# A change to a kernel

A Trainium2 kernel in raw Bass. Each change is traced through the code before it is run; then its result is given, and at the end why.

## The inputs

From the reference program:

~~~python
kernel_name = 'mk_vit_tower_d1_tok_img1024_r4_64fd41'
~~~

The reference program's inputs, by name, type and shape:

~~~text
x: float32 [4, 5, 128, 128]
L0_tok_W: float32 [320, 256]
L0_tok_gamma: float32 [256]
L0_attn_ln_w: float32 [256]
L0_attn_ln_b: float32 [256]
L0_attn_W_qkv: float32 [256, 768]
L0_attn_b_qkv: float32 [768]
L0_attn_W_proj: float32 [256, 256]
L0_attn_b_proj: float32 [256]
L0_ffn_router_w: float32 [256, 8]
L0_ffn_w_in: float32 [8, 256, 256]
L0_ffn_b_in: float32 [8, 256]
L0_ffn_w_out: float32 [8, 256, 256]
L0_ffn_b_out: float32 [8, 256]
~~~

## The kernel

This version passes the check below. Parts that the changes do not touch are left out, as marked.

~~~python
from contextlib import ExitStack
import concourse.bass as bass
from concourse import mybir
F32 = mybir.dt.float32
F32R = mybir.dt.float32r
BF16 = mybir.dt.bfloat16
U32 = mybir.dt.uint32
ALU = mybir.AluOpType
ACT = mybir.ActivationFunctionType
AX = mybir.AxisListType.X
P = 128
B, N, D, H, DH, E = 4, 256, 256, 16, 16, 8
NT = N // P
NC = D // P
KF = 107
NF = 3
EPS = 1e-5
SCALE = DH ** -0.5
Q_PIECE = [0, 0, 1, 1, 0, 2]
K_PIECE = [0, 1, 0, 1, 2, 0]
SLOTS = len(Q_PIECE)
MROW = SLOTS * DH
KSC = MROW + 3
BY_SWDGE = ((1, 0), (1, 2), (1, 5))
G = 4
def build(nc, xT, w_tok, w_attn, w_in, w_out, columns, row_params, b_out, out):
    with ExitStack() as ctx:
        def sb(name, shape, dt=F32):
            return ctx.enter_context(nc.sbuf_tensor(name, shape, dt))
        def sem(name):
            return ctx.enter_context(nc.semaphore(name))
        bank = [ctx.enter_context(nc.psum_tensor(f"bank{i}", [P, 512], F32)) for i in range(8)]
        ps_s, ps_t, ps_l1 = bank[0:2], bank[2:4], bank[4:6]
        ps_l2, ps_x = bank[6], bank[7]
        cols = sb("cols", [P, P + E + 2 * NC + 4 + E * NC])
        at = [0]
        def columns_of(n):
            at[0] += n
            return cols[:, at[0] - n:at[0]]
# ... lines 40 to 54 left out
        OV, OP, OR = 4 * P, 4 * P + D, 4 * P + 2 * D
# ... lines 56 to 59 left out
        wi_lo = sb("wi_lo", [P, E, NC, D], F32R)
        wo_hi = sb("wo_hi", [P, E, NC, D], F32R)
        wo_lo = sb("wo_lo", [P, E, NC, D], F32R)
        stage_o = sb("stage_o", [P, E * NC * D])
# ... lines 64 to 66 left out
        def part(a):
            used[0] += a * D
            return stage_o[:, used[0] - a * D:used[0]].rearrange("p (a n) -> p a n", a=a)
        oT, weighted = part(G), part(NT)
        acc, g = [part(NT), part(NT)], [part(NC), part(NC)]
        lgT, gateT = part(1)[0:E, 0, :], part(1)[0:E, 0, :]
        o_n = oT[:, 0:NT, :]
# ... lines 74 to 92 left out
        m_piece = [sb(f"m_piece{i}", [P, NT, 3, H // 2], BF16) for i in range(2)]
        m_rem = sb("m_rem", [P, NT, H // 2])
        m_row = sb("m_row", [3 * H // 2, N], BF16)
        o_rs = sb("o_rs", [P, NT, H])
        oT_hi, oT_lo = sb("oT_hi", [P, NC, N], F32R), sb("oT_lo", [P, NC, N], F32R)
        x2T_hi, x2T_lo = ([sb(f"x2T_{n}{i}", [P, NC, N], F32R) for i in range(2)] for n in ("hi", "lo"))
        lg_max = sb("lg_max", [P, NT])
        ex = sb("ex", [P, NT, E])
        ex_sum = sb("ex_sum", [P, NT])
        ex_rs = sb("ex_rs", [P, NT])
        pr = sb("pr", [P, NT, E])
        top_p = sb("top_p", [P, NT, 8])
        top_i = sb("top_i", [P, NT, 8], U32)
        top_f = sb("top_f", [P, NT, 8])
        gate_a, gate_b = sb("gate_a", [P, NT, E]), sb("gate_b", [P, NT, E])
        gate = [sb(f"gate{i}", [P, NT, E]) for i in range(2)]
        g_hi, g_lo = ([sb(f"g_{n}{i}", [P, NC, N], F32R) for i in range(2)] for n in ("hi", "lo"))
        d_x = sem("d_x")
        d_wt, d_wa, d_wi, d_wo, d_out = sem("d_wt"), sem("d_wa"), sem("d_wi"), sem("d_wo"), sem("d_out")
        d_cols, d_rowp, d_bo = sem("d_cols"), sem("d_rowp"), sem("d_bo")
        d_stack, d_stack_pool = sem("d_stack"), sem("d_stack_pool")
        d_m = [sem(f"d_m{i}") for i in range(2)]
        dve_own, s_xlo, s_wt, s_wa = sem("dve_own"), sem("s_xlo"), sem("s_wt"), sem("s_wa")
        s_half = sem("s_half")
        s_mv, s_zn, s_vaug, s_max, s_mp, s_h1 = sem("s_mv"), sem("s_zn"), sem("s_vaug"), sem("s_max"), sem("s_mp"), sem("s_h1")
        s_resid, s_on, s_otlo, s_x2, s_x2lo = sem("s_resid"), sem("s_on"), sem("s_otlo"), sem("s_x2"), sem("s_x2lo")
        s_lgmax, s_gate, s_gateT, s_accini, s_acc = sem("s_lgmax"), sem("s_gate"), sem("s_gateT"), sem("s_accini"), sem("s_acc")
        s_znhi, s_znlo = sem("s_znhi"), sem("s_znlo")
        s_tok, s_znTp, s_qkp, s_vp = sem("s_tok"), sem("s_znTp"), sem("s_qkp"), sem("s_vp")
        s_S, s_mT, s_ST, s_pv = sem("s_S"), sem("s_mT"), sem("s_ST"), sem("s_pv")
        s_oTp, s_onTp, s_proj, s_x2Tp = sem("s_oTp"), sem("s_onTp"), sem("s_proj"), sem("s_x2Tp")
        s_lgTp, s_lgp, s_gTp, s_bo = sem("s_lgTp"), sem("s_lgp"), sem("s_gTp"), sem("s_bo")
        s_l1, s_l2 = sem("s_l1"), sem("s_l2")
        s_wahi, s_wihi, s_wohi = sem("s_wahi"), sem("s_wihi"), sem("s_wohi")
        s_znT, s_p0, s_qkf, s_exp = sem("s_znT"), sem("s_p0"), sem("s_qkf"), sem("s_exp")
        s_oT, s_othi, s_x2hi, s_lgT, s_ex = sem("s_oT"), sem("s_othi"), sem("s_x2hi"), sem("s_lgT"), sem("s_ex")
        s_mrow, s_identb, s_warm = sem("s_mrow"), sem("s_identb"), sem("s_warm")
        s_gelu, s_ghi, s_weighted = sem("s_gelu"), sem("s_ghi"), sem("s_weighted")
        pool_own, s_ones, s_nhalf, s_rstd = sem("pool_own"), sem("s_ones"), sem("s_nhalf"), sem("s_rstd")
        s_wilo, s_wolo, s_glo = sem("s_wilo"), sem("s_wolo"), sem("s_glo")
        s_rem, s_p1, s_p2 = ([sem(f"s_{n}{i}") for i in range(2)] for n in ("rem", "p1_", "p2_"))
        def stacked(images):
            return 16 * (2 * SLOTS * images - len(BY_SWDGE))
        out_v = out.rearrange("b (t p) d -> b p t d", p=P)
        def half(bk, i):
            return bk[:, i * N:(i + 1) * N]
        def both(bk):
            return bk[:, :].rearrange("p (t n) -> p t n", n=N)
        def two(i):
            return slice(2 * i, 2 * i + 2)
        def ps_tok(b):
            return ps_l2 if b == 1 else ps_x
        def ps_qk(b, i):
            return {(0, 1): ps_l1[0], (1, 0): ps_l2}.get((b, i), ps_x)
        def ps_v(b):
            return {0: ps_l1[1], 1: ps_l2}.get(b, ps_x)
        def ps_pv(b, i):
            return (ps_s if b else ps_l1)[i]
        def ps_expert(b, e):
            return ps_x if b == B - 1 and e % 2 else ps_l2
        def slot(st, s):
            return st[s * DH:(s + 1) * DH, :, :].rearrange("d (h m) n -> d h (m n)", m=2)
        block = ctx.enter_context(nc.Block())
        @block.sync
        def _(sp):
            def load_x(b):
                if b >= 1:
                    sp.wait_ge(s_xlo, b)
                sp.dma_start(x_raw[:], xT[:, :, b * N:(b + 1) * N]).then_inc(d_x, 16)
            def stack(b):
                if b >= 1:
                    sp.wait_ge(s_ST, H * b)
                for i, (st, table) in enumerate(((q_st, Q_PIECE), (k_st, K_PIECE))):
                    for pc in range(3):
                        if pc == 0:
                            sp.wait_ge(s_p0, 2 * b + i + 1)
                        else:
                            sp.wait_ge((s_p1, s_p2)[pc - 1][i], b + 1)
                        for s in range(SLOTS):
                            if table[s] == pc and not (b == 0 and (i, s) in BY_SWDGE):
                                sp.dma_start(slot(st, s), piece[pc][:, two(i), :]).then_inc(d_stack, 16)
            def max_rows(b, hh):
                sp.wait_ge(s_mrow, 2 * b + hh + 1)
                sp.dma_start(q_st[MROW:KSC, hh * 8:hh * 8 + 8, :], m_row[:]).then_inc(d_m[hh], 16)
            sp.dma_start(wt_raw, w_tok).then_inc(d_wt, 16)
            load_x(0)
            sp.dma_start(stage_a[:], w_attn).then_inc(d_wa, 16)
            sp.dma_start(stage_i[:], w_in).then_inc(d_wi, 16)
            load_x(1)
            sp.wait_ge(s_wt, 1)
            sp.dma_start(wo_raw, w_out).then_inc(d_wo, 16)
            load_x(2)
            stack(0)
            for t in range(B + 1):
                if t < B:
                    for hh in range(2):
                        max_rows(t, hh)
                if t + 1 < B:
                    stack(t + 1)
                if t + 3 < B:
                    load_x(t + 3)
                if t >= 1:
                    sp.wait_ge(s_acc, E * t)
                    sp.dma_start(out_v[t - 1], acc[(t - 1) % 2][:]).then_inc(d_out, 16)
            sp.wait_ge(d_out, 16 * B)
        @block.gpsimd
        def _(pool):
            n_own = [0]
            def link(ins):
                n_own[0] += 1
                ins.then_inc(pool_own, 1)
                pool.wait_ge(pool_own, n_own[0])
            def rsqrt(k):
                pool.wait_ge(s_mv, k + 1)
                link(pool.tensor_scalar(var_eps[:], mv[:, :, 1], EPS, None, ALU.add))
                pool.tensor_tensor(rstd[:], var_eps[:], nhalf[:], ALU.pow).then_inc(s_rstd, 1)
            def g_low(b, e):
                k = E * b + e
                pool.wait_ge(s_gelu, k + 1)
                pool.wait_ge(s_ghi, k + 1)
                if k >= 2:
                    pool.wait_ge(s_l2, k - 1)
                pool.tensor_tensor(g_lo[e % 2][:], g[e % 2][:], g_hi[e % 2][:].bitcast(F32), ALU.subtract).then_inc(s_glo, 1)
            def add_weighted(b, e):
                n_weighted[0] += 1
                pool.wait_ge(s_weighted, n_weighted[0])
                if e == 0:
                    pool.wait_ge(s_accini, b + 1)
                else:
                    pool.wait_ge(s_acc, E * b + e)
                pool.tensor_tensor(acc[b % 2][:], weighted[:], acc[b % 2][:], ALU.add).then_inc(s_acc, 1)
            def wi_low(experts, last=False):
                ins = pool.tensor_tensor(wi_lo[:, experts], wi_raw[:, experts], wi_hi[:, experts].bitcast(F32), ALU.subtract)
                if last:
                    ins.then_inc(s_wilo, 1)
            def wo_low():
                pool.tensor_tensor(wo_lo[:], wo_raw, wo_hi[:].bitcast(F32), ALU.subtract).then_inc(s_wolo, 1)
            n_weighted = [0]
            pool.memset(nhalf[:], -0.5).then_inc(s_nhalf, 1)
# ... lines 232 to 241 left out
            for i, s in BY_SWDGE:
                pc = (Q_PIECE, K_PIECE)[i][s]
                if pc == 0:
                    pool.wait_ge(s_p0, i + 1)
                else:
                    pool.wait_ge((s_p1, s_p2)[pc - 1][i], 1)
                pool.dma_start(slot((q_st, k_st)[i], s), piece[pc][:, two(i), :]).then_inc(d_stack_pool, 16)
            rsqrt(ln_index(1, 1))
            rsqrt(ln_index(1, 2))
            wi_low(slice(4, E), last=True)
            pool.wait_ge(s_wohi, 1)
            wo_low()
            for t in range(B + 1):
                now, front, moe = t < B, 1 <= t < B - 1, t >= 1
                if moe:
                    g_low(t - 1, 0)
                if t >= 2:
                    add_weighted(t - 2, 7)
                if moe:
                    g_low(t - 1, 1)
                    add_weighted(t - 1, 0)
                    g_low(t - 1, 2)
                    add_weighted(t - 1, 1)
                    g_low(t - 1, 3)
                if front:
                    for i in range(3):
                        rsqrt(ln_index(t + 1, i))
                if moe:
                    g_low(t - 1, 4)
                    g_low(t - 1, 5)
                if now:
                    rsqrt(ln_index(t, 3))
                if moe:
                    g_low(t - 1, 6)
                    g_low(t - 1, 7)
        @block.scalar
        def _(act):
            act.dma_start(cols[:], columns).then_inc(d_cols, 16)
            act.dma_start(rowp[:], row_params.partition_broadcast(P)).then_inc(d_rowp, 16)
            act.dma_start(bo[:], b_out).then_inc(d_bo, 16)
            def znT_out(b):
                act.wait_ge(s_znTp, b + 1)
                if b == 0:
                    act.wait_ge(d_cols, 16)
                if b >= 1:
                    act.wait_ge(s_znlo, b)
                    act.wait_ge(s_znhi, b)
                act.activation(znT[:, 0, :], half(ps_tok(b), 0), ACT.Identity, bias=lnb[:, 0:1], scale=lnw[:, 0:1])
                act.activation(znT[:, 1, :], half(ps_tok(b), 1), ACT.Identity, bias=lnb[:, 1:2],
                               scale=lnw[:, 1:2]).then_inc(s_znT, 1)
            def qk_out(b, i):
                act.wait_ge(s_qkp, 2 * b + i + 1)
                if b >= 1:
                    act.wait_ge(d_stack, stacked(b))
                    act.wait_ge(s_rem[i], b)
                for m in range(2):
                    last = act.activation(piece[0][:, 2 * i + m, :], half(ps_qk(b, i), m), ACT.Identity,
                                          bias=bqk[:, 2 * i + m:2 * i + m + 1])
                last.then_inc(s_p0, 1)
                for m in range(2):
                    last = act.activation(qk[:, 2 * i + m, :], half(ps_qk(b, i), m), ACT.Identity,
                                          bias=bqk[:, 2 * i + m:2 * i + m + 1])
                last.then_inc(s_qkf, 1)
            n_warm = [0]
            def load_table(func):
                if n_warm[0]:
                    act.wait_ge(s_warm, n_warm[0])
                else:
                    act.wait_ge(s_nhalf, 1)
                n_warm[0] += 1
                act.activation(warm[:], nhalf[:, 0:1], func).then_inc(s_warm, 1)
            def max_rows_out(b, hh):
                k = 2 * b + hh
                act.wait_ge(s_mT, k + 1)
                if k >= 1:
                    act.wait_ge(d_m[(k - 1) % 2], 16 * ((k - 1) // 2 + 1))
                act.activation(m_row[:], ps_x[0:3 * H // 2, 0:N], ACT.Copy).then_inc(s_mrow, 1)
            def exp(b, h):
                act.wait_ge(s_ST, H * b + h + 1)
                if b == 0 and h == 0:
                    act.wait_ge(s_wilo, 1)
                if H * b + h >= 2 * G:
                    act.wait_ge(s_pv, (H * b + h - 2 * G) // G + 1)
                act.activation(probs[:, h % (2 * G), :, :], both(ps_t[h % 2]), ACT.Exp, scale=SCALE).then_inc(s_exp, 1)
            def o_out(b):
                act.wait_ge(s_pv, G * (b + 1))
                if b == 0:
                    act.wait_ge(s_wolo, 1)
                if b >= 1:
                    act.wait_ge(s_onTp, b)
                for i in range(2):
                    last = act.activation(oT[:, 2 * i:2 * i + 2, :], both(ps_pv(b, i)), ACT.Copy)
                last.then_inc(s_oT, 1)
            def oT_high(b):
                act.wait_ge(s_onTp, b + 1)
                if b >= 1:
                    act.wait_ge(s_proj, b)
                act.activation(oT_hi[:], both(ps_s[0]), ACT.Copy).then_inc(s_othi, 1)
            def x2T_high(b):
                act.wait_ge(s_x2Tp, b + 1)
                if b >= 2:
                    act.wait_ge(s_l1, E * (b - 1))
                act.activation(x2T_hi[b % 2][:], both(ps_t[0]), ACT.Copy).then_inc(s_x2hi, 1)
            def logits(b):
                act.wait_ge(s_lgTp, b + 1)
                if b >= 1:
                    act.wait_ge(s_lgp, b)
                act.activation(lgT, ps_t[1][0:E, 0:N], ACT.Copy).then_inc(s_lgT, 1)
            def logits_exp(b):
                act.wait_ge(s_lgmax, b + 1)
                for tt in range(NT):
                    last = act.activation(ex[:, tt, :], ps_t[0][:, tt * E:(tt + 1) * E], ACT.Exp, bias=lg_max[:, tt:tt + 1])
                last.then_inc(s_ex, 1)
            def gelu(b, e):
                k = E * b + e
                act.wait_ge(s_l1, k + 1)
                if k >= 2:
                    act.wait_ge(s_glo, k - 1)
                for hc in range(NC):
                    last = act.activation(g[e % 2][:, hc, :], half(ps_l1[e % 2], hc), ACT.Gelu_apprx_tanh,
                                          bias=bin_[:, e, hc:hc + 1])
                last.then_inc(s_gelu, 1)
                act.wait_ge(s_gelu, k + 1)
                if k >= 2:
                    act.wait_ge(s_l2, k - 1)
                act.activation(g_hi[e % 2][:], g[e % 2][:], ACT.Copy).then_inc(s_ghi, 1)
            def weigh(b, e):
                act.wait_ge(s_l2, E * b + e + 1)
                if e == 0:
                    act.wait_ge(s_gate, b + 1)
                if b > 0 or e > 0:
                    act.wait_ge(s_acc, E * b + e)
                for tt in range(NT):
                    last = act.activation(weighted[:, tt, :], half(ps_expert(b, e), tt), ACT.Copy,
                                          scale=gate[b % 2][:, tt, e:e + 1])
                last.then_inc(s_weighted, 1)
            act.wait_ge(d_wa, 16)
            act.activation(wa_hi[:, :, 0:OR + E], wa_raw, ACT.Copy).then_inc(s_wahi, 1)
# ... lines 380 to 384 left out
            act.wait_ge(d_wo, 16)
            act.activation(wo_hi[:], wo_raw, ACT.Copy).then_inc(s_wohi, 1)
            qk_out(0, 0)
            qk_out(0, 1)
# ... lines 389 to 441 left out
        def _(dve):
            n_own = [0]
            def link(ins):
                n_own[0] += 1
                ins.then_inc(dve_own, 1)
                dve.wait_ge(dve_own, n_own[0])
            def moments(src, k, meanwhile=None):
                for tt in range(NT):
                    ins = dve.bn_stats(stats[:, tt, :], src[:, tt, :])
                link(ins)
                if k >= 1:
                    dve.wait_ge(s_rstd, k)
                for tt in range(NT):
                    ins = dve.bn_aggr(mv[:, tt, :], stats[:, tt, :])
                ins.then_inc(s_mv, 1)
                if meanwhile:
                    meanwhile()
                dve.wait_ge(s_rstd, k + 1)
            def normed(dst, src):
                for tt in range(NT):
                    ins = dve.tensor_scalar(dst[:, tt, :], src[:, tt, :], mv[:, tt, 0:1], rstd[:, tt:tt + 1],
                                            ALU.subtract, ALU.mult)
                return ins
            def split_x(b):
                dve.wait_ge(d_x, 16 * (b + 1))
                if b >= 1:
                    dve.wait_ge(s_tok, b)
                link(dve.tensor_copy(x_hi[:], x_raw[:]))
                dve.tensor_tensor(x_lo[:], x_raw[:], x_hi[:].bitcast(F32), ALU.subtract).then_inc(s_xlo, 1)
            def wa_low(cols_, chunk):
                dve.wait_ge(s_wahi, 1)
                dve.tensor_tensor(wa_lo[:, chunk, cols_], wa_raw[:, chunk, cols_], wa_hi[:, chunk, cols_].bitcast(F32),
                                  ALU.subtract).then_inc(s_wa, 1)
            def first_norm(b, meanwhile=None):
                dve.wait_ge(s_tok, b + 1)
                tok = both(ps_tok(b))
                moments(tok, ln_index(b, 0), meanwhile)
                link(normed(z, tok))
                if b == 0:
                    dve.wait_ge(d_rowp, 16)
                for tt in range(NT):
                    ins = dve.tensor_tensor(h0[:, tt, :], z[:, tt, :], gam, ALU.mult)
                link(ins)
            def later_norms(b, meanwhile=(None, None)):
                moments(h0, ln_index(b, 1), meanwhile[0])
                link(normed(z, h0))
                moments(z, ln_index(b, 2), meanwhile[1])
                if b >= 1:
                    dve.wait_ge(s_znTp, b)
                if b >= 2:
                    dve.wait_ge(s_x2Tp, b - 1)
                normed(zn, z).then_inc(s_zn, 1)
            def residual(b):
                dve.wait_ge(s_zn, b + 1)
                link(dve.tensor_tensor(z[:], z[:], h0[:], ALU.add))
                for tt in range(NT):
                    ins = dve.tensor_tensor(resid[b % 2][:, tt, :], z[:, tt, :], bp, ALU.add)
                ins.then_inc(s_resid, 1)
                dve.wait_ge(s_resid, b + 1)
            def zn_split(b):
                dve.wait_ge(s_znT, b + 1)
                if b >= 1:
                    dve.wait_ge(s_vp, b)
                dve.tensor_copy(znT_hi[:], znT[:]).then_inc(s_znhi, 1)
                dve.wait_ge(s_znhi, b + 1)
                dve.tensor_tensor(znT_lo[:], znT[:], znT_hi[:].bitcast(F32), ALU.subtract).then_inc(s_znlo, 1)
            def pieces(b, i):
                dve.wait_ge(s_p0, 2 * b + i + 1)
# ... lines 510 to 512 left out
                dve.tensor_tensor(qk_r[:, two(i), :], qk[:, two(i), :], piece[0][:, two(i), :],
                                  ALU.subtract).then_inc(s_rem[i], 1)
                dve.wait_ge(s_rem[i], b + 1)
                if b >= 1:
# ... lines 517 to 519 left out
                dve.tensor_tensor(piece[2][:, two(i), :], qk_r[:, two(i), :], piece[1][:, two(i), :],
                                  ALU.subtract).then_inc(s_p2[i], 1)
            def second_qk_out(i):
                dve.wait_ge(s_qkp, 2 + i + 1)
                dve.wait_ge(d_stack, stacked(1))
                for dst, done in ((piece[0], s_p0), (qk, s_qkf)):
                    for m in range(2):
                        ins = dve.tensor_scalar(dst[:, 2 * i + m, :], half(ps_qk(1, i), m),
                                                bqk[:, 2 * i + m:2 * i + m + 1], None, ALU.add)
                    ins.then_inc(done, 1)
            def v_out(b):
                dve.wait_ge(s_vp, b + 1)
                if b == 0:
                    dve.wait_ge(s_ones, 2)
                    dve.wait_ge(d_rowp, 16)
                if b >= 1:
                    dve.wait_ge(s_pv, G * b)
                for tt in range(NT):
                    ins = dve.tensor_tensor(v_aug[:, tt, :, 0:DH],
                                            half(ps_v(b), tt).rearrange("p (h d) -> p h d", d=DH),
                                            bv.rearrange("p (h d) -> p h d", d=DH), ALU.add)
                ins.then_inc(s_vaug, 1)
            def head_max(b, h):
                dve.wait_ge(s_S, H * b + h + 1)
                dve.tensor_reduce(neg_max[:, :, h], both(ps_s[h % 2]), AX, ALU.max, negate=True).then_inc(s_max, 1)
            def max_piece(b, hh, i):
                k = 2 * b + hh
                whole, pc = neg_max[:, :, 8 * hh:8 * hh + 8], m_piece[hh]
                if i == 0:
                    dve.wait_ge(s_max, H * b + 8 * hh + 8)
                    if b >= 1:
                        dve.wait_ge(s_mT, k - 1)
                    ins = dve.tensor_copy(pc[:, :, 0, :], whole)
                else:
                    dve.wait_ge(s_mp, 4 * k + i)
                if i == 1:
                    ins = dve.tensor_tensor(m_rem[:], whole, pc[:, :, 0, :], ALU.subtract)
                if i == 2:
                    ins = dve.tensor_copy(pc[:, :, 1, :], m_rem[:])
                if i == 3:
                    ins = dve.tensor_tensor(pc[:, :, 2, :], m_rem[:], pc[:, :, 1, :], ALU.subtract)
                ins.then_inc(s_mp, 1)
            def add_expert(b, e):
                k = E * b + e
                dve.wait_ge(s_l2, k + 1)
                a = acc[b % 2]
                if e == 0:
                    dve.wait_ge(s_accini, b + 1)
                else:
                    dve.wait_ge(s_acc, k)
                for tt in range(NT):
                    ins = dve.scalar_tensor_tensor(out=a[:, tt, :], in0=half(ps_expert(b, e), tt), scalar=gate[b % 2][:, tt, e:e + 1],
                                                   in1=a[:, tt, :], op0=ALU.mult, op1=ALU.add)
                ins.then_inc(s_acc, 1)
            def normalise(b):
                dve.wait_ge(s_oTp, b + 1)
                heads = [ps_t[tt][:, :].rearrange("p (h d) -> p h d", d=2 * DH) for tt in range(NT)]
                for tt in range(NT):
                    ins = dve.reciprocal(o_rs[:, tt, :], heads[tt][:, :, DH])
                link(ins)
                for tt in range(NT):
                    ins = dve.tensor_tensor(o_n[:, tt, :].rearrange("p (h d) -> p h d", d=DH), heads[tt][:, :, 0:DH],
                                            o_rs[:, tt, :].unsqueeze(2).to_broadcast([P, H, DH]), ALU.mult)
                ins.then_inc(s_on, 1)
            def oT_low(b):
                dve.wait_ge(s_othi, b + 1)
                dve.tensor_tensor(oT_lo[:], both(ps_s[0]), oT_hi[:].bitcast(F32), ALU.subtract).then_inc(s_otlo, 1)
            def attn_out(b, meanwhile):
                h1 = acc[b % 2]
                dve.wait_ge(s_proj, b + 1)
                if b >= 2:
                    dve.wait_ge(d_out, 16 * (b - 1))
                dve.tensor_tensor(h1[:], both(ps_s[1]), resid[b % 2][:], ALU.add).then_inc(s_h1, 1)
                dve.wait_ge(s_h1, b + 1)
                moments(h1, ln_index(b, 3), meanwhile)
                dve.wait_ge(s_znTp, min(b + 2, B))
                if b >= 1:
                    dve.wait_ge(s_x2Tp, b)
                normed(x2, h1).then_inc(s_x2, 1)
            def x2T_low(b):
                dve.wait_ge(s_x2hi, b + 1)
                dve.tensor_tensor(x2T_lo[b % 2][:], both(ps_t[0]), x2T_hi[b % 2][:].bitcast(F32),
                                  ALU.subtract).then_inc(s_x2lo, 1)
            def logits_max(b):
                dve.wait_ge(s_lgp, b + 1)
                lg = ps_t[0][:, 0:NT * E].rearrange("p (t e) -> p t e", e=E)
                dve.tensor_reduce(lg_max[:], lg, AX, ALU.max, negate=True).then_inc(s_lgmax, 1)
            def gates(b):
                dve.wait_ge(s_ex, b + 1)
                link(dve.tensor_reduce(ex_sum[:], ex[:], AX, ALU.add))
                link(dve.reciprocal(ex_rs[:], ex_sum[:]))
                link(dve.tensor_tensor(pr[:], ex[:], ex_rs[:].unsqueeze(2).to_broadcast([P, NT, E]), ALU.mult))
                for tt in range(NT):
                    ins = dve.max(top_p[:, tt, :], pr[:, tt, :])
# ... lines 614 to 620 left out
                for tt in range(NT):
                    for i, dst in enumerate((gate_a, gate_b)):
                        ins = dve.tensor_scalar(dst[:, tt, :], iota, top_f[:, tt, i:i + 1], top_p[:, tt, i:i + 1],
                                                ALU.is_equal, ALU.mult)
                link(ins)
                dve.tensor_tensor(gate[b % 2][:], gate_a[:], gate_b[:], ALU.add).then_inc(s_gate, 1)
            def gates_transposed(b):
                dve.wait_ge(s_gTp, b + 1)
                dve.tensor_copy(gateT, ps_t[1][0:E, 0:N]).then_inc(s_gateT, 1)
            def first_acc(b):
                dve.wait_ge(s_bo, b + 1)
                dve.tensor_tensor(acc[b % 2][:], both(ps_t[0]), acc[b % 2][:], ALU.add).then_inc(s_accini, 1)
            dve.wait_ge(d_wt, 16)
            dve.tensor_copy(wt_hi[:], wt_raw[:]).then_inc(s_half, 1)
            dve.wait_ge(d_x, 16)
            dve.tensor_copy(x_hi[:], x_raw[:]).then_inc(s_half, 1)
            dve.wait_ge(s_half, 2)
            dve.tensor_tensor(wt_lo[:], wt_raw[:], wt_hi[:].bitcast(F32), ALU.subtract).then_inc(s_wt, 1)
            dve.tensor_tensor(x_lo[:], x_raw[:], x_hi[:].bitcast(F32), ALU.subtract).then_inc(s_xlo, 1)
            link(dve.memset(wa_hi[:, :, OR + E:OR + P].bitcast(F32), 0.0))
            link(dve.memset(wa_lo[:, :, OR + E:OR + P].bitcast(F32), 0.0))
# ... lines 642 to 651 left out
            for t in range(B + 1):
                now, front, moe = t < B, 1 <= t < B - 1, t >= 1
                def heads(h, t=t):
                    if t == 1:
                        h = h + 8 if h < 8 else H
                    if t < B and h < H:
                        head_max(t, h)
                        head_max(t, h + 1)
# ... lines 660 to 671 left out
                for i in range(4):
                    if now and t != 1:
                        max_piece(t, 0, i)
                    if t < B and t != 1:
                        head_max(t, 8 + i)
                heads(12)
# ... lines 678 to 681 left out
                if moe:
                    add_expert(t - 1, 2)
                if front:
                    first_norm(t + 1)
# ... lines 686 to 693 left out
                if t + 2 < B:
                    split_x(t + 2)
                if t == 0:
                    v_out(1)
                if now:
                    normalise(t)
                if moe:
                    add_expert(t - 1, 3)
                if front:
                    zn_split(t + 1)
                if now:
                    oT_low(t)
                if moe:
                    add_expert(t - 1, 4)
                if now:
                    attn_out(t, (lambda b=t + 1: pieces(b, 0)) if front else (lambda: head_max(1, 0)) if t == 0 else None)
                if t == 0:
                    head_max(1, 1)
                if moe:
                    add_expert(t - 1, 5)
                if front:
                    pieces(t + 1, 1)
                if now:
                    x2T_low(t)
                if t == 0:
                    head_max(1, 2)
                    head_max(1, 3)
                if moe:
                    add_expert(t - 1, 6)
                if front:
                    v_out(t + 1)
                if now:
                    logits_max(t)
                if t == 0:
                    head_max(1, 4)
                if now:
                    gates(t)
                if t == 0:
                    for h in range(5, 8):
                        head_max(1, h)
            add_expert(B - 1, 7)
        @block.tensor
        def _(pe):
            def product(o, pairs):
                for i, (w, x) in enumerate(pairs):
                    mm = pe.matmul(o, w, x, start=(i == 0), stop=(i == len(pairs) - 1))
                return mm
            def three(w_hi, w_lo, x_hi_, x_lo_):
                return [(w_hi, x_hi_), (w_lo, x_hi_), (w_hi, x_lo_)]
            def tok(b):
                if b == 0:
                    pe.wait_ge(s_half, 2)
                else:
                    pe.wait_ge(s_xlo, b + 1)
                if b >= 2:
                    pe.wait_ge(s_mrow, 2 * b)
                for tt in range(NT):
                    c = slice(tt * P, (tt + 1) * P)
                    for i, (x, w) in enumerate(((x_hi, wt_hi), (x_hi, wt_lo), (x_lo, wt_hi))):
                        if b == 0 and tt == 0 and i == 1:
                            pe.wait_ge(s_wt, 1)
                        if b == 0 and tt == 0 and i == 2:
                            pe.wait_ge(s_xlo, 1)
                        for c3 in range(NF):
                            mm = pe.matmul(half(ps_tok(b), tt), x[:, c3, c], w[:, c3, :],
                                           start=(i + c3 == 0), stop=(i == 2 and c3 == NF - 1))
                mm.then_inc(s_tok, 1)
            def zn_transposes(b):
                pe.wait_ge(s_zn, b + 1)
                if b == 0:
                    pe.wait_ge(d_cols, 16)
                for c in range(NC):
                    for tt in range(NT):
                        mm = pe.transpose(ps_tok(b)[:, c * N + tt * P:c * N + (tt + 1) * P],
                                          zn[:, tt, c * P:(c + 1) * P], ident)
                mm.then_inc(s_znTp, 1)
            def qk_product(b, i):
                if i == 0:
                    pe.wait_ge(s_znhi, b + 1)
                    pe.wait_ge(s_znlo, b + 1)
                    if b == 0:
                        pe.wait_ge(s_wa, 2)
# ... lines 776 to 779 left out
                for m in range(2):
                    cs = slice((2 * i + m) * P, (2 * i + m + 1) * P)
                    mm = product(half(ps_qk(b, i), m), [
                        pr for c in range(NC)
                        for pr in three(wa_hi[:, c, cs], wa_lo[:, c, cs], znT_hi[:, c, :], znT_lo[:, c, :])])
                mm.then_inc(s_qkp, 1)
            def v_product(b):
# ... lines 787 to 792 left out
                for tt in range(NT):
                    t_ = slice(tt * P, (tt + 1) * P)
                    mm = product(half(ps_v(b), tt), [
                        pr for c in range(NC)
                        for pr in three(znT_hi[:, c, t_], znT_lo[:, c, t_], wa_hi[:, c, OV:OP], wa_lo[:, c, OV:OP])])
                mm.then_inc(s_vp, 1)
            def scores(b, h):
# ... lines 800 to 807 left out
                for tt in range(NT):
                    mm = pe.matmul(half(ps_s[h % 2], tt), q_st[0:MROW, h, tt * P:(tt + 1) * P],
                                   k_st[0:MROW, h, :], start=True, stop=True)
                mm.then_inc(s_S, 1)
            def max_transposes(b, hh):
# ... lines 813 to 817 left out
                elif b < 2:
                    pe.wait_ge(s_qkf, 3 * b + 1)
                else:
                    pe.wait_ge(s_vaug, b + 1)
                for tt in range(NT):
                    mm = pe.matmul(ps_x[0:3 * H // 2, tt * P:(tt + 1) * P],
                                   m_piece[hh][:, tt, :, :].rearrange("p r h -> p (r h)"), ident_b[:],
                                   start=True, stop=True)
# ... lines 826 to 839 left out
            def pv(b, gr):
                pe.wait_ge(s_exp, H * b + G * (gr + 1))
                if gr == 0:
                    pe.wait_ge(s_vaug, b + 1)
                    if b == 0:
                        pe.wait_ge(s_qkf, 2)
                    else:
                        pe.wait_ge(s_max, H * (b + 1))
                for tt in range(NT):
# ... lines 849 to 854 left out
            def o_transposes(b):
                pe.wait_ge(s_oT, b + 1)
                pe.wait_ge(s_exp, H * (b + 1))
                for tt in range(NT):
                    for gr in range(G):
                        mm = pe.transpose(ps_t[tt][:, gr * P:(gr + 1) * P], oT[:, gr, tt * P:(tt + 1) * P], ident)
                mm.then_inc(s_oTp, 1)
            def on_transposes(b):
                pe.wait_ge(s_on, b + 1)
                for c in range(NC):
                    for tt in range(NT):
                        mm = pe.transpose(ps_s[0][:, c * N + tt * P:c * N + (tt + 1) * P],
                                          o_n[:, tt, c * P:(c + 1) * P], ident)
                mm.then_inc(s_onTp, 1)
            def projection(b):
                pe.wait_ge(s_othi, b + 1)
                pe.wait_ge(s_otlo, b + 1)
                for tt in range(NT):
                    t_ = slice(tt * P, (tt + 1) * P)
                    mm = product(half(ps_s[1], tt), [
                        pr for c in range(NC)
                        for pr in three(oT_hi[:, c, t_], oT_lo[:, c, t_], wa_hi[:, c, OP:OR], wa_lo[:, c, OP:OR])])
                mm.then_inc(s_proj, 1)
            def x2_transposes(b):
                pe.wait_ge(s_x2, b + 1)
                for c in range(NC):
                    for tt in range(NT):
                        mm = pe.transpose(ps_t[0][:, c * N + tt * P:c * N + (tt + 1) * P],
                                          x2[:, tt, c * P:(c + 1) * P], ident)
                mm.then_inc(s_x2Tp, 1)
            def router(b):
                pe.wait_ge(s_x2hi, b + 1)
                pe.wait_ge(s_x2lo, b + 1)
                rt = slice(OR, OR + P)
                product(ps_t[1][:, 0:N], [
                    pr for c in range(NC)
                    for pr in three(wa_hi[:, c, rt], wa_lo[:, c, rt], x2T_hi[b % 2][:, c, :], x2T_lo[b % 2][:, c, :])
                ]).then_inc(s_lgTp, 1)
            def logits_transposes(b):
                pe.wait_ge(s_lgT, b + 1)
                for tt in range(NT):
                    mm = pe.transpose(ps_t[0][:, tt * E:(tt + 1) * E], lgT[:, tt * P:(tt + 1) * P], ident[0:E, 0:E])
                mm.then_inc(s_lgp, 1)
            def gate_transposes(b):
                pe.wait_ge(s_gate, b + 1)
                for tt in range(NT):
                    mm = pe.transpose(ps_t[1][0:E, tt * P:(tt + 1) * P], gate[b % 2][:, tt, :], ident)
                mm.then_inc(s_gTp, 1)
            def b_out_product(b):
                pe.wait_ge(s_gateT, b + 1)
                if b == 0:
                    pe.wait_ge(d_bo, 16)
                for tt in range(NT):
                    mm = pe.matmul(half(ps_t[0], tt), gateT[:, tt * P:(tt + 1) * P], bo[:], start=True, stop=True)
                mm.then_inc(s_bo, 1)
            def layer1(b, e):
                k = E * b + e
                if k == 0:
                    pe.wait_ge(s_wilo, 1)
                    pe.wait_ge(s_oT, 1)
                if k >= 2:
                    pe.wait_ge(s_gelu, k - 1)
                for hc in range(NC):
                    hs = slice(hc * P, (hc + 1) * P)
                    mm = product(half(ps_l1[e % 2], hc), [
                        pr for c in range(NC)
                        for pr in three(wi_hi[:, e, c, hs], wi_lo[:, e, c, hs],
                                        x2T_hi[b % 2][:, c, :], x2T_lo[b % 2][:, c, :])])
                mm.then_inc(s_l1, 1)
            def layer2(b, e):
                k = E * b + e
                pe.wait_ge(s_ghi, k + 1)
                if k == 0:
                    pe.wait_ge(s_wolo, 1)
                    pe.wait_ge(s_vaug, 2)
                pending = k - 2 if b == B - 1 and e >= 2 else k - 1
                if pending >= 0:
                    if pending % E in BY_POOL and not (pending // E == B - 1 and pending % E == 7):
                        pe.wait_ge(s_weighted, weighted_before(pending) + 1)
                    else:
                        pe.wait_ge(s_acc, pending + 1)
                for tt in range(NT):
                    t_ = slice(tt * P, (tt + 1) * P)
                    for i, (hc, w) in enumerate([(hc, w) for w in (wo_hi, wo_lo) for hc in range(NC)]):
                        pe.matmul(half(ps_expert(b, e), tt), g_hi[e % 2][:, hc, t_], w[:, e, hc, :], start=(i == 0), stop=False)
                    pe.wait_ge(s_glo, k + 1)
                    for hc in range(NC):
                        mm = pe.matmul(half(ps_expert(b, e), tt), g_lo[e % 2][:, hc, t_], wo_hi[:, e, hc, :],
                                       start=False, stop=(hc == NC - 1))
                mm.then_inc(s_l2, 1)
            tok(0)
            zn_transposes(0)
            tok(1)
            qk_product(0, 0)
            qk_product(0, 1)
            v_product(0)
            for t in range(B + 1):
                now, front, moe = t < B, 1 <= t < B - 1, t >= 1
                def heads(h, t=t):
                    if t == 1:
                        h = h + 8 if h < 8 else H
                    if t < B and h < H:
                        scores(t, h)
                        scores(t, h + 1)
                if t != 1:
                    heads(0)
                if t >= 2:
                    layer1(t - 1, 0)
                    layer1(t - 1, 1)
                if t == 1:
                    heads(0)
                    max_transposes(1, 0)
                    layer2(0, 0)
                heads(2)
                if t == 0:
                    zn_transposes(1)
                if t == 1:
# ... lines 972 to 984 left out
                if moe:
                    layer2(t - 1, 1)
                if now and t != 1:
                    max_transposes(t, 0)
                heads(12)
                if moe:
                    layer1(t - 1, 3)
                heads(14)
                if moe and not now:
                    layer2(t - 1, 2)
                if now:
                    for pair in range(H // 2):
                        scores_t(t, 2 * pair)
                        scores_t(t, 2 * pair + 1)
                        if pair == 0 and moe:
                            layer2(t - 1, 2)
                        if pair == (0 if t else 1):
                            max_transposes(t, 1)
                        if pair == 0 and moe:
                            layer1(t - 1, 4)
                        if pair == 1 and front:
                            tok(t + 1)
                        if pair in (2, 4) and t == 0:
                            qk_product(1, (2, 4).index(pair))
                        if pair == 4 and moe:
                            layer1(t - 1, 5)
                        if pair in (3, 5, 7):
                            pv(t, pair // 2 - 1)
                    pv(t, G - 1)
                    if t == 0:
                        v_product(1)
                if moe and not now:
                    layer1(t - 1, 4)
                if moe:
                    layer2(t - 1, 3)
                if moe and not now:
                    layer1(t - 1, 5)
                if now:
# ... lines 1023 to 1071 left out
BY_POOL = (0, 1, 7)
def weighted_before(k):
    return sum(j % E in BY_POOL for j in range(k))
def ln_index(b, i):
    if i < 3:
        return i if b == 0 else 3 + 4 * (b - 1) + i
    return 3 + 4 * b + (3 if b + 1 < B else 0)
def kernel(x, L0_tok_W, L0_tok_gamma, L0_attn_ln_w, L0_attn_ln_b, L0_attn_W_qkv, L0_attn_b_qkv,
# ... lines 1080 to 1086 left out
    def chunks(a):
        padded = np.zeros((KF * NF, a.shape[1]), a.dtype)
        padded[:320] = a
        return padded.reshape(NF, KF, -1).transpose(1, 0, 2)
    def rows(a):
        return a.reshape(NC, P, -1).transpose(1, 0, 2)
# ... lines 1093 to 1095 left out
    arrays = {
# ... lines 1097 to 1102 left out
        "columns": np.concatenate([
            np.eye(P, dtype=f32), np.tile(np.arange(E, dtype=f32), (P, 1)),
# ... lines 1105 to 1112 left out
    for name, a in arrays.items():
        ins[name + "_dram"] = np.ascontiguousarray(a)
        args.append(nc.dram_tensor(name + "_dram", a.shape, mybir.dt.from_np(a.dtype), kind="ExternalInput").ap())
    args.append(nc.dram_tensor("out_dram", (B, N, D), F32, kind="ExternalOutput").ap())
# ... lines 1117 to 1120 left out
~~~

## The check

Each version is built for the chip and then run in the instruction-level simulator with its race detector on. The run must end, and the outputs must be finite and agree with the reference within bounds. A version can fail by a data race, a semaphore race, a deadlock, NaN or inf, wrong values, a read of memory that it has not written, or a refusal by the build. The simulator fills memory that was never written with NaN and refuses most reads of bytes that still belong to an earlier tile.

## Change 1, to the kernel above

~~~diff
--- before.py
+++ after.py
@@ -150,6 +150,7 @@
             return (ps_s if b else ps_l1)[i]
         def ps_expert(b, e):
             return ps_x if b == B - 1 and e % 2 else ps_l2
+        ps_last = [ps_x, ps_s[0]]
         def slot(st, s):
             return st[s * DH:(s + 1) * DH, :, :].rearrange("d (h m) n -> d h (m n)", m=2)
         block = ctx.enter_context(nc.Block())
@@ -191,10 +192,13 @@
                     stack(t + 1)
                 if t + 3 < B:
                     load_x(t + 3)
-                if t >= 1:
+                if 1 <= t < B:
                     sp.wait_ge(s_acc, E * t)
                     sp.dma_start(out_v[t - 1], acc[(t - 1) % 2][:]).then_inc(d_out, 16)
-            sp.wait_ge(d_out, 16 * B)
+            for tt in range(NT):
+                sp.wait_ge(s_acc, E * B + tt)
+                sp.dma_start(out_v[B - 1, :, tt, :], acc[(B - 1) % 2][:, tt, :]).then_inc(d_out, 16)
+            sp.wait_ge(d_out, 16 * (B - 1 + NT))
         @block.gpsimd
         def _(pool):
             n_own = [0]
@@ -273,6 +277,7 @@
                     rsqrt(ln_index(t, 3))
                 if moe:
                     g_low(t - 1, 6)
+                if moe and now:
                     g_low(t - 1, 7)
         @block.scalar
         def _(act):
@@ -571,6 +576,18 @@
                     ins = dve.scalar_tensor_tensor(out=a[:, tt, :], in0=half(ps_expert(b, e), tt), scalar=gate[b % 2][:, tt, e:e + 1],
                                                    in1=a[:, tt, :], op0=ALU.mult, op1=ALU.add)
                 ins.then_inc(s_acc, 1)
+            def last_g_low():
+                dve.wait_ge(s_ghi, E * B)
+                dve.wait_ge(s_l2, E * B - 2)
+                dve.tensor_tensor(g_lo[1][:], g[1][:], g_hi[1][:].bitcast(F32), ALU.subtract).then_inc(s_glo, 1)
+            def last_add():
+                dve.wait_ge(s_acc, E * B - 1)
+                a = acc[(B - 1) % 2]
+                for tt in range(NT):
+                    dve.wait_ge(s_l2, E * B + tt)
+                    dve.scalar_tensor_tensor(out=a[:, tt, :], in0=half(ps_last[tt], 0),
+                                             scalar=gate[(B - 1) % 2][:, tt, E - 1:E], in1=a[:, tt, :],
+                                             op0=ALU.mult, op1=ALU.add).then_inc(s_acc, 1)
             def normalise(b):
                 dve.wait_ge(s_oTp, b + 1)
                 heads = [ps_t[tt][:, :].rearrange("p (h d) -> p h d", d=2 * DH) for tt in range(NT)]
@@ -718,7 +735,7 @@
                 if t == 0:
                     head_max(1, 2)
                     head_max(1, 3)
-                if moe:
+                if moe and now:
                     add_expert(t - 1, 6)
                 if front:
                     v_out(t + 1)
@@ -731,7 +748,9 @@
                 if t == 0:
                     for h in range(5, 8):
                         head_max(1, h)
-            add_expert(B - 1, 7)
+            last_g_low()
+            add_expert(B - 1, 6)
+            last_add()
         @block.tensor
         def _(pe):
             def product(o, pairs):
@@ -927,21 +946,23 @@
                 if k == 0:
                     pe.wait_ge(s_wolo, 1)
                     pe.wait_ge(s_vaug, 2)
+                last = k == E * B - 1
                 pending = k - 2 if b == B - 1 and e >= 2 else k - 1
                 if pending >= 0:
-                    if pending % E in BY_POOL and not (pending // E == B - 1 and pending % E == 7):
+                    if pending % E in BY_POOL:
                         pe.wait_ge(s_weighted, weighted_before(pending) + 1)
                     else:
                         pe.wait_ge(s_acc, pending + 1)
                 for tt in range(NT):
                     t_ = slice(tt * P, (tt + 1) * P)
+                    o = half(ps_last[tt], 0) if last else half(ps_expert(b, e), tt)
                     for i, (hc, w) in enumerate([(hc, w) for w in (wo_hi, wo_lo) for hc in range(NC)]):
-                        pe.matmul(half(ps_expert(b, e), tt), g_hi[e % 2][:, hc, t_], w[:, e, hc, :], start=(i == 0), stop=False)
+                        pe.matmul(o, g_hi[e % 2][:, hc, t_], w[:, e, hc, :], start=(i == 0), stop=False)
                     pe.wait_ge(s_glo, k + 1)
                     for hc in range(NC):
-                        mm = pe.matmul(half(ps_expert(b, e), tt), g_lo[e % 2][:, hc, t_], wo_hi[:, e, hc, :],
-                                       start=False, stop=(hc == NC - 1))
-                mm.then_inc(s_l2, 1)
+                        mm = pe.matmul(o, g_lo[e % 2][:, hc, t_], wo_hi[:, e, hc, :], start=False, stop=(hc == NC - 1))
+                    if last or tt == NT - 1:
+                        mm.then_inc(s_l2, 1)
             tok(0)
             zn_transposes(0)
             tok(1)
~~~

### Trace

1. Hunks in order.
- `ps_last = [ps_x, ps_s[0]]`: a name for banks 7 and 0.
- SP: image 3's output goes out in two DMAs, on `s_acc` 32 and 33. The final wait is `d_out` 16*(3+2) = 80.
- Pool: `g_low(3, 7)` is dropped, while `g_low(3, 6)` stays.
- DVE: new `last_g_low` (`g[1]`, `g_hi[1]`, `g_lo[1]`, `s_ghi`, `s_l2`, `s_glo`) and `last_add` (`ps_last`, `gate[1]`, `acc[1]`, `s_l2`, `s_acc`).
- DVE order: `add_expert(3, 6)` moves behind `last_g_low()`, then `last_add()`.
- PE `layer2`: k = 31 writes half 0 of each `ps_last` bank and increments `s_l2` once per tt. The BY_POOL condition is simplified.

2. `s_l2` counts. k = 0..30 give 31. At k = 31 the `if last or tt == NT - 1` line gives 32 after tt 0 and 33 after tt 1. `dve.wait_ge(s_l2, E * B + tt)` asks for 32 and 33. For k < 31 only tt 1 increments, as before. The counts agree.

3. `s_acc` counts. Experts k = 0..30 give 31. `last_add` waits 31, then increments to 32 (tt 0) and 33 (tt 1). `add_expert(3, 6)` has k = 30, waits `s_acc` 30 and makes 31. SP's 32 covers `acc[1][:, 0, :]` and its 33 covers `acc[1][:, 1, :]`. The first DMA reads tt 0 while DVE writes tt 1, which are disjoint bytes. The same-engine read of `acc` after `add_expert(3, 6)` is closed by `dve.wait_ge(s_acc, E * B - 1)`.

4. `d_out`: images 0 to 2 give 48 and the two halves give 32, total 80. `attn_out(3)` waits 32, and the image 3 DMAs are issued only after `s_acc` 32, long after it. `out_v[B - 1, :, tt, :]` is [128, 256], matching `acc[1][:, tt, :]`. Closed.

5. PE's banks at k = 31. pending = 29, 29 % 8 = 5 is not in BY_POOL, so PE waits `s_acc` 30. That is `add_expert(3, 5)`, the last reader of `ps_x` (e = 5 is odd in image 3). `ps_s[0]` was last read by `oT_high(3)` and `oT_low(3)`. PE waited `s_othi` 4 and `s_otlo` 4 in `projection(3)`, earlier in its order. Both banks are free. While DVE reads `ps_x` for tt 0, PE writes `ps_s[0]`, another bank. Each group begins with `start` at i = 0 and no other group is open in its bank.

6. The condition in `layer2`: the removed clause needed pending = 31, but pending never exceeds 29. No effect. At k = 24 pending is 23, so `s_weighted` is waited as before.

7. Operands of `last_g_low`. `s_ghi` 32 means `g_hi[1]` for k = 31 is written, and ACT's `act.wait_ge(s_gelu, k + 1)` before it covers `g[1]`. Overwriting `g_lo[1]`: its last reader is layer2 k = 29, and `dve.wait_ge(s_l2, E * B - 2)` is 30. That also covers Pool's `g_low(3, 5)` write, since PE waited `s_glo` 30 there. The data of `g_lo[1]` are safe, and an SBUF subtraction is legal on DVE.

8. Can the order on `s_glo` fail now that it has two incrementers? Until now every increment came from Pool, in its FIFO order. Now increment 31 is Pool's `g_low(3, 6)` and increment 32 is DVE's `last_g_low`. PE at k = 30 does `pe.wait_ge(s_glo, k + 1)`, that is 31, and then reads `g_lo[0]`.
What orders DVE after Pool's k = 30?
- DVE's waits are `s_ghi` 32 and `s_l2` 30. `s_l2` 30 covers layer2 k = 29, hence only `s_glo` 30.
- `s_ghi` 32 comes from ACT's `gelu(3, 7)`, whose waits, besides its own `s_gelu` 32, are `s_l1` 32, `s_glo` k - 1 = 30 and `s_l2` 30. None asks for `s_glo` 31.
- `s_l1` 32 is `layer1(3, 7)`, which itself waits `s_gelu` 30.
- `add_expert(3, 6)`, whose `s_l2` 31 would have carried the order, is placed after `last_g_low()`.

9. One way remains for an order: PE issuing `layer1(3, 7)` after `layer2(3, 6)`. The calls for the last experts are among the omitted lines. The printed last trip goes `layer1(t - 1, 3)`, `layer2(t - 1, 2)`, `layer1(t - 1, 4)`, `layer2(t - 1, 3)`, `layer1(t - 1, 5)`, so layer1 of e + 1 precedes layer2 of e. Within the printed part nothing puts layer1 behind. The order of the omitted calls is not certain, but no printed wait supplies the missing edge.

10. Run the bad case. `s_glo` = 30. ACT finishes `g_hi` for k = 30, and Pool starts the k = 30 subtraction. ACT goes on to `gelu(3, 7)` and its `g_hi`, needing nothing from Pool's k = 30. With Pool slow, DVE subtracts and increments to 31. PE's wait for 31 at k = 30 passes and it reads `g_lo[0]`, still holding k = 28's values or half written. So different increments can meet that wait. Contrast `s_acc`, also shared by Pool and DVE: every increment there waits on the preceding value. `s_glo` has no such chain. In `link`, the pool and DVE counters are separate semaphores, so they add no order either.

11. Deadlock? Pool's `g_low(3, 6)` needs `s_gelu` 31, `s_ghi` 31 and `s_l2` 29, none of which needs `last_g_low`. PE k = 30 needs `s_acc` 29. PE k = 31 needs `s_acc` 30 from `add_expert(3, 5)`, which stands ahead of `last_g_low` on DVE. No cycle.

12. Weighing. Banks, counts, output DMAs and operands close. The open fault is the pair of unordered increments of `s_glo` by Pool (k = 30) and DVE (k = 31), against PE's wait for 31. It exists whether or not the simulated timing turns it around. The consequence would be a racing read of `g_lo[0]`, but the semaphore itself is met first. The forecast is a semaphore race, with doubt left only by the omitted PE order and by how the detector treats increments that land in the right order.

Verdict before the run: it fails with a semaphore race (chance of passing: 14 in 100).

### Result

The version failed with a semaphore race.

~~~text
SemaphoreRace: DVE (I-1825) increments semaphore 178:s_glo from 31 to 32 and is not ordered after PE (I-3792)'s wait for it >= 31, which can be met by Pool (I-400) (incremented it to 31) and also by this update: on hardware the wait may pass after either.
~~~

## Trying a fix

Steps 8 and 10 found it: DVE I-1825 is the increment of `s_glo` in `last_g_low`, Pool I-400 that of `g_low(3, 6)`, and PE I-3792 the wait for 31 at k = 30. The repair here orders DVE's increment after Pool's; waiting there keeps the early subtraction.

~~~diff
--- before.py
+++ after.py
@@ -580,4 +580,5 @@
                 dve.wait_ge(s_ghi, E * B)
                 dve.wait_ge(s_l2, E * B - 2)
+                dve.wait_ge(s_glo, E * B - 1)
                 dve.tensor_tensor(g_lo[1][:], g[1][:], g_hi[1][:].bitcast(F32), ALU.subtract).then_inc(s_glo, 1)
             def last_add():
~~~

DVE now waits for `s_glo` 31, which only Pool's k = 30 increment can supply, so 32 comes after the increments that PE's wait counts. Pool's `g_low(3, 6)` needs `s_gelu` 31, `s_ghi` 31 and `s_l2` 29, nothing from `last_g_low` or later, so no cycle arises. Counts are unchanged. The left-out calls and a fault hidden behind the first one, in the split output or the banks, leave a small risk. Chance of passing: 91 in 100.

The patched version passed the check.

The patched version passed, not run on a chip. The run confirms that one added wait clears the message and that no deadlock follows. The patch cures the fault. It gives up the overlap of DVE's last subtraction with Pool's k = 30 subtraction. Calling `add_expert(B - 1, 6)` before `last_g_low()` would also carry the order, through its wait for `s_l2` 31, but takes back the change's order on DVE; no run tested that.

## Why change 1 failed

The deciding rule: an increment that a wait for at least a count did not count is safe when it is ordered after the wait, or after the increments that the wait counted. DVE's had neither order. Before the change Pool made every increment of `s_glo`, in `g_low` order, so each one was ordered after those that a wait for a lower count had counted, and the second half of the rule held.

On a chip the values could come out wrong, since the Trainium skill's architecture overview says the engines run in parallel and synchronize only through semaphores. If DVE finishes ahead of Pool, PE may read `g_lo[0]` while it is stale or half written. How often that timing occurs was not run.

The trace in hindsight. The forecast was right, and for the right cause. Steps 8 and 10 decided it.

One supporting remark in step 10 is false: "every increment there waits on the preceding value". In `last_add`, `s_acc` 31 is waited for once before the loop. The increment to 33 then waits for `s_l2` 33, not `s_acc` 32; both last increments come from DVE. `add_weighted` at `e == 0` does not wait on `s_acc` itself either: it waits for `s_weighted` and `s_accini`, and for b > 0 the preceding value is asked for by `weigh` on ACT. The finding does not depend on this.

Step 9 rested on PE calls that are left out, and step 12 kept that doubt. The failing run settles it: no left-out call supplied the order. The patched version supplies it with a wait for Pool's increment, leaving DVE unordered against PE's wait itself, and that was enough.

To carry over. When one step of a counted series moves to another engine but keeps the shared semaphore, follow the new incrementer's waits back. For each wait for a lower count that the new increment could meet, check that it is ordered after the increments that the wait counts, or after the wait itself.
